# Two-layer graph network with gathered edge messages, windowed sums and normalisation

A Trainium2 kernel in raw Bass, and a series of changes to it. Each change is traced through the code, then its result is given.

The kernel runs two message-passing layers over 200000 edges, cut into 391 groups of 512 edges, and normalises the 12500 node rows after each layer. In the first layer the pool engine gathers source rows into an eight-slot ring `edge`, PE transposes them and runs a two-matrix edge network, ScalarE moves results out of PSUM, the high part of each message among them, and DVE builds one-hot windows and writes the low part of each message. PE then sums messages into 48-node windows with `msg` and `hot`, and DVE adds each window into `acc`. Some rows are selected on chip by products with `at_place` instead of being gathered. Each engine runs its own unrolled step loop, and counting semaphores such as `trans`, `awin`, `pre`, `msgp`, `high`, `msg` and `seg` order the engines.

## The inputs

The reference program's inputs, by name, type and shape:

~~~text
x: float32 [12500, 48]
src: int32 [200000]
dst: int32 [200000]
edge_attr_32: float32 [200000, 32]
edge_attr_48: float32 [200000, 48]
L0_gnn_W1: float32 [128, 128]
L0_gnn_b1: float32 [128]
L0_gnn_W2: float32 [128, 48]
L0_gnn_b2: float32 [48]
L1_gnn_eps: float32 [1]
~~~

## The kernel

This version passes the check below. Parts that the changes do not touch are left out, as marked.

~~~python
import math
from contextlib import ExitStack
import concourse.bass as bass
from concourse import mybir
F32 = mybir.dt.float32
F32R = mybir.dt.float32r
I32 = mybir.dt.int32
U32 = mybir.dt.uint32
ALU = mybir.AluOpType
ACT = mybir.ActivationFunctionType
AX = mybir.AxisListType
N = 12500
D = 48
DE = 32
H = 128
E = 200000
P = 128
TILES = 4
GE = P * TILES
UNROLL = 4
WIN = 48
GROUPS = -(-E // GE)
ITERS = -(-GROUPS // UNROLL)
LAST = GROUPS - 1 - (ITERS - 1) * UNROLL
SLOTS = ITERS * UNROLL
EPAD = SLOTS * GE
HALVES = SLOTS // 2
CHUNKS = 10
CN = N // CHUNKS
CB = 10
NP = CN // CB
PAIRS = SLOTS // 2
PARTS = 2
RING = 8
TALL = P // 2
SUMS = 2 * D + 1
MSGW = 100
HB = CB // 2
PIECES = 2 * CHUNKS
EARLY = CHUNKS - 1
NORM_ITER = ITERS - 1 - 2 * EARLY
ACCW = P * ITERS
XROWS = N + 1
TROWS = -(-(XROWS + P) // P) * P
NORM_EPS = 1e-5
PLACED = 3
BANKS = 4
SPLIT_X = 8
FIRST_PICK, LAST_PICK = SPLIT_X + PIECES // 4 + 1, 2 * ITERS - 3
SPLIT_X1 = LAST_PICK
LAST_HALVES = ((EARLY - 1, 1), (EARLY, 1))
ROUND = 1.5 * 2 ** 23
FIRST = 4
LISTED, SPLITS = 3, 4
SRC_AT = PIECES * HB * D - SLOTS * TILES
def plan(rates, last_group):
    picks, units, done, begun = [], {}, 0, None
    for s, rate in rates:
        units[s] = []
        for n in range(math.ceil(done), math.ceil(done + rate)):
            at, end = s + (n - done) / rate, s + (n + 1 - done) / rate
            if n % CHUNKS == 0:
                begun = at
            units[s].append((n // CHUNKS, n % CHUNKS))
            if n % CHUNKS == CHUNKS - 1:
                select = math.ceil(end - 0.38)
                picks.append((select + 1, math.floor(begun - 1.9), select))
        done += rate
    kept = [p for p in picks if p[0] <= last_group]
    return kept, {s: [(q, c) for q, c in u if q < len(kept)] for s, u in units.items()}
def thirds_of(products):
    n = len(products)
    return [n * k // 3 - 1 for k in (1, 2, 3)] if n >= 3 else []
def plan_pairs(first, last):
    picks, units = [], {}
    for s in range(first, last, 4):
# ... lines 77 to 84 left out
AHEAD = 2
PLAN0, PRODUCTS0 = plan_pairs(FIRST_PICK, LAST_PICK)
PICK0_OF = {group: q for q, (group, _, _) in enumerate(PLAN0)}
PLAN, PRODUCTS = plan([(s, 10 if s < 0 else 8 if s < UNROLL * NORM_ITER else 7) for s in range(-AHEAD, GROUPS)], GROUPS - 1)
PICK_OF = {group: q for q, (group, _, _) in enumerate(PLAN)}
THIRDS0 = {u[k] for u in PRODUCTS0.values() for k in thirds_of(u)}
THIRDS = {u[k] for s, u in PRODUCTS.items() if s >= 0 for k in thirds_of(u)}
# ... lines 92 to 95 left out
def build(nc, x, xT, src_tiles, dst_tiles, dst_groups, e32, e48, w1, w2, b1, b2, eps, ident, iota, center, normed,
          src_rows, src_columns, places, earlier, spare, out):
    ctx = ExitStack()
    with ctx:
        def sb(name, shape, dt=F32):
            return ctx.enter_context(nc.sbuf_tensor(name, shape, dt))
        def pb(name, shape, dt=F32):
            return ctx.enter_context(nc.psum_tensor(name, shape, dt))
        def sem(name):
            return ctx.enter_context(nc.semaphore(name))
        def sems(name, n):
            return [sem(f"{name}{k}") for k in range(n)]
        rows_dram = nc.dram_tensor("rows_dram", (SLOTS, P), F32, kind="Internal").ap()
        x1_dram = nc.dram_tensor("x1_dram", (N, D), F32, kind="Internal").ap()
        table = [nc.dram_tensor(f"table{n}_dram", (TROWS, D), F32, kind="Internal").ap() for n in range(2)]
# ... lines 111 to 132 left out
        rel = sb("rel", [P, SLOTS, TILES])
        dst_t = rel[:, :, :].rearrange("p g t -> p (g t)").bitcast(I32)
        idx = sb("idx", [P, 2, TILES], U32)
        edge = sb("edge", [P, RING, TILES, P])
        hot = sb("hot", [P, UNROLL, TILES, WIN], F32R)
        x_win = sb("x_win", [P, UNROLL, TALL])
        w_edge = sb("w_edge", [P, UNROLL, H])
        edgeT = sb("edgeT", [P, UNROLL, GE])
        hT = sb("hT", [H, 2, GE])
        by_slot = edgeT[:, :, :].rearrange("p u e -> p (u e)")
        e48_sb = by_slot[:, GE:GE + UNROLL * TILES * D].rearrange("p (u t f) -> p u t f", u=UNROLL, t=TILES)
        pre1 = by_slot[:, GE + UNROLL * TILES * D:GE + 2 * UNROLL * TILES * D].rearrange("p (u t f) -> p u t f", u=UNROLL, t=TILES)
        msg = sb("msg", [P, UNROLL, TILES, MSGW], F32R)
        places_sb = sb("places_sb", [NP, CHUNKS])
        at_place = sb("at_place", [NP, PLACED, CHUNKS, P], F32R)
        place_row = sb("place_row", [NP, PLACED, P])
        col_place = sb("col_place", [P, SLOTS])
        spread = col_place[0:ITERS, :].rearrange("p (q c) -> p q c", c=UNROLL)
        col_rest = sb("col_rest", [P, SLOTS])
# ... lines 152 to 215 left out
        s_listed = sem("s_listed")
        s_rows_x = sem("s_rows_x")
        s_turned = sem("s_turned")
        s_rows = sem("s_rows")
        s_rows_dram = sem("s_rows_dram")
        s_rel = sem("s_rel")
        s_dst_again = sem("s_dst_again")
        N_CONST = 17
        def layer_sems(n):
            per_slot = {"edges": 2 if n else RING // 2, "rows": RING, "row": PLACED, **({} if n else {"window": UNROLL})}
            counts = ("onehot", "awin", "stat", "trans", "edgeT", "pre", "h", "msgp", "sum", "high", "msg", "seg", "acc",
                      "parts", "zeroed", "places", "third", "ten", "picked", "staged", "nodes",
                      "resid", "square", "var", "std", "rstd", "norm")
            return {**{w: sems(f"s{n}_{w}", k) for w, k in per_slot.items()}, **{w: sem(f"s{n}_{w}") for w in counts}}
        def general_sems(n):
            counts = ("zeroed", "table", "idx", "edges", "dst", "rows", "trans", "edgeT", "pre", "h", "msgp", "sum",
                      "msg", "row", "same", "merged", "addend", "added", "step")
            return {w: sem(f"g{n}_{w}") for w in counts}
        S0, S1 = layer_sems(0), layer_sems(1)
        G0, G1 = general_sems(0), general_sems(1)
        block = ctx.enter_context(nc.Block())
        def wait_group(eng, s, i, u, back=0):
            if UNROLL * i + u - back < 0:
                return
            eng.wait_ge(s, i * UNROLL + (u - back + 1))
        def wait_count(eng, s, h, per, n):
            if isinstance(h, int) and per * h + n <= 0:
                return
            eng.wait_ge(s, h * per + n)
        def peeled(eng, body, count):
            body(0)
            with eng.Fori(1, count) as i:
                body(i)
        def chunk_of(i):
            late = i - NORM_ITER
            return divmod(late, 2) if 0 <= late < 2 * EARLY else None
        def layer(body, tail):
            for g in range(GROUPS + tail):
                i, u = divmod(g, UNROLL)
                body(i, u, chunk_of(i), chunk_of(i - 1))
        def layer_by_pairs(body):
            for p in range(HALVES + 3):
                body(p)
        def pair(p):
            return [g for g in (2 * p, 2 * p + 1) if p >= 0 and g < GROUPS]
        def wait_for(eng, s, g):
            if g >= 0:
                eng.wait_ge(s, g + 1)
        def piece_at(p, back):
            if p - back == 2 * ITERS - 5:
                return EARLY - 1, 1
            late = (p - back) // 2 - NORM_ITER
            return divmod(late, 2) if (p - back) % 2 == 0 and 0 <= late < 2 * EARLY - 1 else None
        def is_group(i, u):
            return 0 <= i * UNROLL + u < GROUPS
        def number(piece, after=0):
            return piece[0] * 2 + (piece[1] + after)
        def gathered(S, g):
            return TILES - 1 if g in (PICK_OF if S is S1 else PICK0_OF) else TILES
        def landed(S, g):
            return 16 * sum(gathered(S, k) for k in range(g % RING, g + 1, RING))
        def turns(q):
            return q // PLACED + 1
        def groups_of(i):
            return range(LAST + 1 if last_iteration(i) else UNROLL)
        def first_iteration(i):
            return isinstance(i, int) and i == 0
        def last_iteration(i):
            return isinstance(i, int) and i == ITERS - 1
# ... lines 285 to 299 left out
        def one(t, piece):
            return t[:, bass.ds(number(piece), 1)]
        def nodes_in_psum(piece):
            bank = ps_early if piece in LAST_HALVES else ps_nodes
            return bank[0:NP, 0:HB * D].unsqueeze(1)
        def chunks_of(nodes):
            return nodes.rearrange("p (c h) n -> p c (h n)", h=2)
        def by_chunk(sums):
            return sums[:, 0:N].rearrange("d (c n) -> d c n", c=CHUNKS)
        def by_node(dram):
            return dram.rearrange("(c p k) f -> p c (k f)", c=CHUNKS, p=NP)
        def store_chunk(sp, n, c):
            S, dram, nodes, done = ((S0, x1_dram, feats, s_x1), (S1, out, resid, s_out))[n]
            sp.wait_ge(S["norm"], number((c, 1), 1))
            sp.dma_start(by_node(dram)[:, bass.ds(c, 1)], chunks_of(nodes)[:, bass.ds(c, 1)]).then_inc(done, 16)
        @block.sync
        def _(sp):
            def load_e32(done, half, slot):
                sp.dma_start(edge[:, slot:slot + 2, :, 2 * D:P].rearrange("p g t f -> p (g t) f"),
                             e32[bass.ds(half, 1), :, :].rearrange("a p (t f) -> (a p) t f", f=DE)).then_inc(done, 16)
            def load_e48(done, half, slot):
                sp.dma_start(e48_sb[:, slot:slot + 2, :, :].rearrange("p g t f -> p (g t f)"),
                             e48[bass.ds(half, 1), :, :].rearrange("a p n -> (a p) n")).then_inc(done, 16)
            first = FIRST * UNROLL * TILES
            sp.dma_start(src_all[:, 0:first], src_tiles[:, 0:first]).then_inc(s_first_src, 16)
            sp.dma_start(dst_g, dst_groups).then_inc(s_dst_g, 16)
            sp.dma_start(dst_t, dst_tiles).then_inc(s_dst_t, 16)
            held = []
            def load_row(S, q, group):
                if q >= PLACED:
                    sp.wait_ge(S["places"], q - PLACED + 1)
                sp.dma_start(place_row[:, q % PLACED, :], rows_dram[group:group + 1, :].to_broadcast([NP, P])).then_inc(S["row"][q % PLACED], 16)
            def load_rows(steps):
                for q, (group, find, _) in enumerate(PLAN):
                    if find in steps:
                        load_row(S1, q, group)
            starts = []
            def loads0(p):
                i = p // 2
                if p % 2 == 0:
                    starts[:] = first_nodes(sp, held, "first", i)
                if p == 2 * LISTED + 6:
                    sp.wait_ge(s_rows, 1)
                    sp.dma_start(rows_dram.rearrange("(k p) e -> p k e", k=SPLITS), rows_sb.rearrange("p (k e) -> p k e", k=SPLITS)
                                 ).then_inc(s_rows_dram, 16)
                    sp.wait_ge(s_rows_dram, 16)
                for q, (group, find, _) in enumerate(PLAN0):
                    if find == p:
                        load_row(S0, q, group)
                wait_for(sp, S0["trans"], 2 * p - RING + 1)
                load_e32(S0["edges"][p % (RING // 2)], p, 2 * p % RING)
                wait_for(sp, S0["awin"], p - 2)
                for g in pair(p):
                    sp.dma_start(x_win[0:D, g % UNROLL, 0:WIN], xT[:, bass.ds(starts[g % UNROLL], WIN)]).then_inc(S0["window"][g % UNROLL], 16)
                if p in (4, 6):
                    for k in range(CHUNKS // 2 * (p // 2 - 2), CHUNKS // 2 * (p // 2 - 1)):
                        sp.dma_start(chunks_of(feats)[:, k:k + 1], by_node(x[0:N, :])[:, k:k + 1]).then_inc(s_rows_x, 16)
                stored = i - NORM_ITER - 6
                if p % 2 == 1 and stored >= 0 and stored % 2 == 0:
                    store_chunk(sp, 0, stored // 2)
            def loads1(i, c):
                if first_iteration(i):
                    sp.wait_ge(S0["pre"], GROUPS)
                for h in range(2):
                    wait_group(sp, S1["sum"], i, 2 * h + 1, back=UNROLL)
                    load_e48(S1["edges"][h], i * 2 + h, 2 * h)
                    if not first_iteration(i):
# ... lines 367 to 373 left out
            def loads_and_stores():
                for i in range(1, ITERS):
                    stored = i - NORM_ITER - 3
                    loads1(i, stored // 2 if stored >= 0 and stored % 2 == 0 else None)
            def windowed():
                for p in range(3):
                    loads0(p)
                sp.wait_ge(s_set, 2)
                for c in range(CHUNKS):
                    sp.dma_start(by_chunk(acc[0:D, :])[:, bass.ds(c, 1), :], by_chunk(xT)[:, bass.ds(c, 1), :]).then_inc(s_xT, 16)
                first = FIRST * UNROLL * TILES
                sp.dma_start(src_all[:, first:], src_tiles[:, first:]).then_inc(s_src, 16)
                for p in range(3, HALVES):
                    loads0(p)
                sp.wait_ge(S0["places"], len(PLAN0))
                load_rows(range(-UNROLL, -1))
                loads1(0, None)
                loads_and_stores()
                store_chunk(sp, 1, EARLY - 1)
                store_chunk(sp, 1, EARLY)
                sp.wait_ge(s_x1, 16 * CHUNKS)
                sp.wait_ge(s_out, 16 * CHUNKS)
# ... lines 396 to 423 left out
        def _(pool):
            def gather(cols, rows_of, index, done):
                pool.indirect_dma_start(out=cols, out_offset=None, in_=rows_of,
                                        in_offset=bass.IndirectOffsetOnAxis(ap=index, axis=0)).then_inc(done, 16)
            def src_of(i, u, t):
                return src_all[:, (i * UNROLL + u) * TILES + t:(i * UNROLL + u) * TILES + t + 1]
            def thirds_before(products, step):
                return sum(len(thirds_of(u)) for s, u in products.items() if 0 <= s < step)
            def in_step(g, k):
                p = g // 2 - 2
                if k == 0:
                    wait_for(pool, S0["awin"], p)
                elif k == 1:
                    wait_for(pool, S0["msgp"], 2 * p - 4)
                elif k < 4:
                    wait_for(pool, S0["pre"], 2 * p - 4 + k)
                elif k < 7 and p >= 0 and thirds_of(PRODUCTS0.get(p, ())):
                    pool.wait_ge(S0["third"], thirds_before(PRODUCTS0, p) + k - 3)
            def in_thirds(g, t):
                step = g - 4
                if step >= 0 and t < 3 and thirds_of(PRODUCTS.get(step, ())):
                    pool.wait_ge(S1["third"], thirds_before(PRODUCTS, step) + t + 1)
            def gathers(S, rows_of, read, i):
                for u in groups_of(i):
                    g = i * UNROLL + u
                    wait_for(pool, S[read], g - RING)
                    for t in range(gathered(S, g)):
                        if S is S0:
                            in_step(g, g % 2 * TILES + t)
                        else:
                            in_thirds(g, t)
                        pool.sem_inc(s_passed, 1)
                        gather(edge[:, g % RING, t, D:2 * D], rows_of, src_of(i, u, t), S["rows"][g % RING])
            pool.wait_ge(s_first_src, 16)
            gathers(S0, x, "trans", 0)
            def windowed():
                def others(S, rows_of, read):
                    for i in range(1, ITERS):
                        if S is S0 and i == FIRST:
                            pool.wait_ge(s_src, 16)
                        gathers(S, rows_of, read, i)
                others(S0, x, "trans")
                pool.wait_ge(s_x1, 16 * CHUNKS)
                gathers(S1, x1_dram, "sum", 0)
                others(S1, x1_dram, "sum")
            def general_layer(G, n):
                def steps(h):
                    for u in range(2):
                        pool.wait_ge(G["idx"], h * 16 + 16)
                        wait_count(pool, G["dst"], h, 2, u + 1)
                        pool.sem_inc(s_passed, 1)
                        for t in range(TILES):
# ... lines 476 to 478 left out
                        for t in range(TILES):
                            wait_count(pool, G["addend"], h, 2 * TILES, u * TILES + t + 1)
                            pool.sem_inc(s_passed, 1)
                            pool.indirect_dma_start(out=table[n], in_=addend[:, :], in_offset=None, compute_op=ALU.add,
                                                    out_offset=bass.IndirectOffsetOnAxis(ap=target[:, :], axis=0),
                                                    ).then_inc(G["added"], 16)
                pool.wait_ge(G["table"], 16)
                peeled(pool, steps, HALVES)
            def general():
                for u in range(UNROLL):
                    pool.wait_ge(S0["rows"][u], 16 * TILES)
                general_layer(G0, 0)
                pool.wait_ge(s_x1, 16 * CHUNKS)
                general_layer(G1, 1)
            by_width(pool, general, windowed)
        @block.scalar
        def _(act):
            act.dma_start(ident_sb[:, :], ident).then_inc(s_ident, 16)
            act.dma_start(normed_sb[:, :], normed).then_inc(s_normed, 16)
            for dst, src in ((iota_sb[:, :], iota), (w2_sb[:, :], w2), (b1_sb[:, :], b1),
                             (places_sb[:, :], places), (b2_sb[:, :], b2.to_broadcast([P, D])), (res_scale[:, :], eps.to_broadcast([P, 1])),
                             *((c[k * D:(k + 1) * D, :], center) for c in (center0, center1) for k in range(2)), (w_full[:, :], w1), (earlier_sb[:, :], earlier),
                             (spare_sb[:, :], spare)):
                act.dma_start(dst, src).then_inc(s_const, 16)
            for u in range(UNROLL):
                act.dma_start(w_edge[D:P, u, :], w1[D:P, :]).then_inc(s_const, 16)
            act.wait_ge(s_const, 16 * N_CONST)
            def squares(S, slot, centred):
                nc.scalar.activation(square[:, slot:slot + 1, :], centred, ACT.Square).then_inc(S["square"], 1)
            def deviations(S, c):
                act.wait_ge(S["var"], number(c, 1))
                nc.scalar.activation(one(std, c), one(var, c), ACT.Sqrt, bias=norm_eps[0:NP, :], scale=1.0 / D).then_inc(S["std"], 1)
            def squares_of_sums(n, S, c):
                act.wait_ge(S["resid" if n else "nodes"], number(c, 1))
                squares(S, c[1], one(resid, c) if n else nodes_in_psum(c))
            def stage(S, i, c):
                act.wait_ge(S["acc"], i * UNROLL)
                nc.scalar.activation(staged[:, :].unsqueeze(1), by_chunk(acc[0:SUMS, :])[:, bass.ds(c, 1), :], ACT.Copy).then_inc(S["staged"], 1)
            def steps0(p):
                for g in pair(p):
                    wait_for(act, S0["trans"], g)
                    nc.scalar.activation(edgeT[:, g % UNROLL, :], ps_t[g % 2][:, :], ACT.Copy).then_inc(S0["edgeT"], 1)
                for g in pair(p - 2):
                    wait_for(act, S0["msgp"], pair(p - 2)[-1])
                    wait_for(act, S0["seg"], g - UNROLL)
                    nc.scalar.activation(msg[:, g % UNROLL, :, 0:D], ps_m[:, g % 2, :, :], ACT.Copy).then_inc(S0["high"], 1)
                if piece_at(p, 5) is not None:
                    deviations(S0, piece_at(p, 5))
                for g in pair(p - 1):
                    wait_for(act, S0["pre"], g)
                    nc.scalar.activation(hT[:, g % 2, :], ps_h[g % 2][:, :], ACT.Relu, bias=b1_sb[:, :]).then_inc(S0["h"], 1)
                c = piece_at(p, 3)
                if c is not None and c[1] == 0:
                    stage(S0, (p - 3) // 2, c[0])
                if piece_at(p, 4) is not None:
                    squares_of_sums(0, S0, piece_at(p, 4))
                if p == 2 * LISTED + 3:
                    act.wait_ge(s_turned, 1)
                    nc.scalar.activation(rows_sb, ps_rows, ACT.Copy).then_inc(s_rows, 1)
            def steps1(i, u, c, before):
                if before is not None and u == 1:
                    squares_of_sums(1, S1, before)
                if is_group(i, u):
                    wait_group(act, S1["sum"], i, u)
                    nc.scalar.activation(msg[:, u, :, 0:D], pre1[:, u, :, :], ACT.Relu).then_inc(S1["high"], 1)
                if c is not None and c[1] == 0 and u == 2:
                    stage(S1, i, c[0])
                if before is not None and u == 2:
                    deviations(S1, before)
            def windowed():
                for n, S in ((0, S0), (1, S1)):
                    if n == 0:
                        layer_by_pairs(steps0)
                        act.wait_ge(S0["msg"], GROUPS)
                        nc.scalar.activation(ps_iota, iota_sb[:, :], ACT.Copy).then_inc(s_iota, 1)
                    else:
                        layer(steps1, 0)
                    for h in range(2):
                        squares_of_sums(n, S, (EARLY, h))
                    for h in range(2):
                        deviations(S, (EARLY, h))
            def norm(S):
                for m in range(PIECES + 1):
                    if m < PIECES:
                        if m >= 2:
                            act.wait_ge(S["var"], m - 1)
                        act.wait_ge(S["resid"], m + 1)
                        squares(S, m % 2, one(resid, divmod(m, 2)))
                    if m >= 1:
                        deviations(S, divmod(m - 1, 2))
            def general_steps0(h):
                for u in range(2):
                    wait_count(act, G0["trans"], h, 2, u + 1)
                    nc.scalar.activation(edgeT[:, 0, :], ps_t[0][:, :], ACT.Copy).then_inc(G0["edgeT"], 1)
                    wait_count(act, G0["pre"], h, 2, u + 1)
                    nc.scalar.activation(hT[:, 0, :], ps_h[0][:, :], ACT.Relu, bias=b1_sb[:, :]).then_inc(G0["h"], 1)
            def general_steps1(h):
                for u in range(2):
                    wait_count(act, G1["sum"], h, 2, u + 1)
                    nc.scalar.activation(pre1[:, 1, :, :], pre1[:, 0, :, :], ACT.Relu).then_inc(G1["msg"], 1)
            def general():
                peeled(act, general_steps0, HALVES)
                norm(S0)
                peeled(act, general_steps1, HALVES)
                norm(S1)
            act.wait_ge(s_set, 1)
            nc.scalar.activation(root_eps[:, :], norm_eps[:, :], ACT.Sqrt).then_inc(s_table, 1)
            act.wait_ge(s_table, 1)
            by_width(act, general, windowed)
        @block.tensor
        def _(pe):
# ... lines 590 to 597 left out
            def sum_messages(S, g):
                if S is S1 and g % 2 == 0:
                    wait_for(pe, S["acc"], g - 1)
                wait_for(pe, S["msg"], g)
                for t in range(TILES):
                    last = nc.tensor.matmul(ps_s[g % 2], lhsT=msg[:, g % UNROLL, t, 0:SUMS], rhs=hot[:, g % UNROLL, t, :],
                                            start=(t == 0), stop=(t == TILES - 1))
                last.then_inc(S["seg"], 1)
            def output_layer(g):
                wait_for(pe, S0["h"], g)
                for t in range(TILES):
                    last = nc.tensor.matmul(ps_m[:, g % 2, t, :], lhsT=hT[:, g % 2, t * P:(t + 1) * P], rhs=w2_sb[:, :],
                                            start=True, stop=True)
                last.then_inc(S0["msgp"], 1)
            def turn_places():
                n = SLOTS // SPLITS
# ... lines 614 to 616 left out
                last.then_inc(s_turned, 1)
            def transposes(g):
                pe.wait_ge(S0["rows"][g % RING], landed(S0, g))
                for t in range(TILES):
                    if t == 1:
                        pe.wait_ge(S0["window"][g % UNROLL], 16 * (g // UNROLL) + 16)
                    last = nc.tensor.transpose(ps_t[g % 2][:, t * P:(t + 1) * P], edge[:, g % RING, t, :], ident_sb[:, :])
                last.then_inc(S0["trans"], 1)
            def edges_there(p):
                pe.wait_ge(S0["edges"][p % (RING // 2)], 16 * (p // (RING // 2)) + 16)
            def steps0(p):
                if pair(p):
                    if p < 3:
                        edges_there(p)
                    if not PRODUCTS0.get(p - 1):
                        wait_for(pe, S0["onehot"], pair(p)[-1])
                    wait_for(pe, S0["edgeT"], 2 * p - 1)
                    for g in pair(p):
                        transposes(g)
                    wait_for(pe, *((S0["stat"], 2 * p - 1) if p < 4 else (S0["acc"], 2 * p - 7)))
                    first = 2 * p % UNROLL
                    nc.tensor.matmul(ps_as[:, 0:H], lhsT=x_win[:, first:first + 2, :].rearrange("d g n -> d (g n)"), rhs=w_full[:, :],
                                     start=True, stop=True).then_inc(S0["awin"], 1)
                else:
                    wait_for(pe, S0["acc"], 2 * p - 7)
                for g in pair(p - 3):
                    sum_messages(S0, g)
                for g in pair(p - 2):
                    output_layer(g)
                if p >= 2 and pair(p + 1):
                    edges_there(p + 1)
                for g in pair(p - 1):
                    wait_for(pe, S0["edgeT"], g)
                    if p < 4:
                        wait_for(pe, S0["stat"], g)
                    nc.tensor.matmul(ps_h[g % 2][:, :], lhsT=w_edge[:, g % UNROLL, :], rhs=edgeT[:, g % UNROLL, :],
                                     start=True, stop=True).then_inc(S0["pre"], 1)
                if p == FIRST_PICK:
                    pe.wait_ge(S0["parts"], PARTS * PIECES)
                products = PRODUCTS0.get(p, ())
                pick_rows(S0, products[:-1], [ps_early])
                if products:
                    wait_for(pe, S0["onehot"], pair(p + 1)[-1])
                pick_rows(S0, products[-1:], [ps_early])
                if p == 2 * LISTED + 2:
                    turn_places()
                c = piece_at(p, 4)
                if c is not None:
                    pe.wait_ge(S0["staged"], c[0] + 1)
                    if c == (EARLY - 1, 1):
                        pe.wait_ge(S0["picked"], 2 * len(PLAN0))
                    elif c != (0, 0):
                        pe.wait_ge(S0["norm"], number(c))
                    to_nodes(S0, staged, c)
# ... lines 671 to 704 left out
            def windowed():
                layer_by_pairs(steps0)
                last_to_nodes(S0)
                pe.wait_ge(S0["parts"], 2 * PARTS * PIECES)
                for step in range(-AHEAD, 0):
                    pick_rows(S1, PRODUCTS[step], ps_picked)
                layer(steps1, 2)
                last_to_nodes(S1)
# ... lines 713 to 736 left out
            def general_steps1(h):
                for u in range(2):
                    merge_tiles(G1, h, u)
            def general():
                pe.wait_ge(s_known, 2)
                peeled(pe, general_steps0, HALVES)
                peeled(pe, general_steps1, HALVES)
            by_width(pe, general, windowed)
        @block.vector
        def _(dve):
            def linked(s):
                count = [0]
                def link(ins):
                    count[0] += 1
                    ins.then_inc(s, 1)
                    dve.wait_ge(s, count[0])
# ... lines 753 to 788 left out
            def list_places(step):
# ... lines 790 to 799 left out
                else:
                    nc.vector.tensor_tensor(col_rest[:, :], col_rest[:, :], src_col, ALU.add).then_inc(s_listed, 1)
            def onehots(g, rows, numbers):
                return nc.vector.tensor_tensor(rows, numbers.unsqueeze(1).to_broadcast([P, TILES, WIN]),
                                               rel[:, g:g + 1, :].rearrange("p g t -> p (g t)").unsqueeze(2)
                                               .to_broadcast([P, TILES, WIN]), ALU.is_equal)
            starts, held = [], []
            def accumulate(S, g):
                if g % UNROLL == 0:
                    starts[:] = first_nodes(dve, held, S["acc"].name, g // UNROLL)
                first = starts[g % UNROLL]
                if S is S1 or g % 2 == 1:
                    wait_for(dve, S["acc"], g - 1)
                if S is S1 and g % 2 == 0:
                    wait_for(dve, S["seg"], min(g + 1, GROUPS - 1))
                nc.vector.tensor_tensor(acc[0:SUMS, bass.ds(first, WIN)], acc[0:SUMS, bass.ds(first, WIN)], ps_s[g % 2], ALU.add).then_inc(S["acc"], 1)
            def low_part(S, g):
                slot = g % UNROLL
                high = msg[:, slot, :, 0:D].bitcast(F32)
                if S is S0:
                    nc.vector.tensor_tensor(msg[:, slot, :, D:2 * D], ps_m[:, g % 2, :, :], high, ALU.subtract).then_inc(S["msg"], 1)
                else:
                    nc.vector.scalar_tensor_tensor(msg[:, slot, :, D:2 * D], pre1[:, slot, :, :], 0.0, high, ALU.max, ALU.subtract).then_inc(S["msg"], 1)
            def offset_messages(p):
                for g in pair(p):
                    onehots(g, hot[:, g % UNROLL, :, :], iota_sb[:, :])
                if pair(p):
                    wait_for(dve, S0["high"], pair(p)[-1])
                for q, (_, find, _) in enumerate(PLAN0):
                    if find == p + 2:
                        find_places(S0, q)
                for g in pair(p):
                    low_part(S0, g)
            def place_windows(p):
                if not pair(p - 3):
                    wait_for(dve, S0["awin"], p)
                for g in pair(p):
                    nc.vector.tensor_copy(w_edge[0:WIN, g % UNROLL, :], ps_a[g % 2]).then_inc(S0["stat"], 1)
            def zero_sums(read, c, pieces=1):
                dve.wait_ge(read, c * pieces + pieces)
                nc.vector.tensor_copy(by_chunk(acc[0:SUMS, :])[:, bass.ds(c, 1), :], zeros[0:SUMS, :].unsqueeze(1).to_broadcast([SUMS, 1, CN])).then_inc(S0["zeroed"], 1)
            def steps0(p):
                for q, (_, _, select) in enumerate(PLAN0):
                    if select == p:
                        select_rows(S0, PLAN0, q, [ps_early])
                if p == 3:
                    dve.wait_ge(s_xT, 16 * CHUNKS)
                if pair(p - 3):
                    wait_for(dve, S0["seg"], pair(p - 3)[-1])
                if pair(p):
                    place_windows(p)
                for g in pair(p - 3):
                    accumulate(S0, g)
                if 2 * LISTED <= p < 2 * LISTED + 2:
                    for step in range(2):
                        list_places(2 * (p - 2 * LISTED) + step)
                for g in pair(p + 1):
                    onehots(g, edge[:, g % RING, :, 0:WIN], iota_sb[:, :]).then_inc(S0["onehot"], 1)
                if p == 0:
                    nc.vector.memset(acc[0:SUMS, 0:N], 0.0).then_inc(s_set, 1)
                if piece_at(p, 6) is not None:
                    divide(S0, piece_at(p, 6), in_psum(piece_at(p, 6)), feats)
                offset_messages(p - 2)
                if SPLIT_X <= p < SPLIT_X + PIECES // 4:
                    dve.wait_ge(s_rows_x, 16 * CHUNKS)
                    for m in range(4 * (p - SPLIT_X), 4 * (p - SPLIT_X) + 4):
                        split(divmod(m, 2), 0)
                c = piece_at(p, 4)
                if c is not None and c[1] == 1:
                    zero_sums(S0["staged"], c[0])
                if piece_at(p, 5) is not None:
                    sum_squares(S0, piece_at(p, 5))
                for m in range(2 * EARLY):
                    if p == (2 * ITERS + 1 if m == 2 * EARLY - 1 else max(SPLIT_X1 + m // 5, 2 * (NORM_ITER + m) + 6)):
                        split(divmod(m, 2), PIECES)
            def find_places(S, q):
                dve.wait_ge(S["row"][q % PLACED], 16 * turns(q))
                nc.vector.tensor_tensor(at_place[:, q % PLACED, :, :], place_row[:, q % PLACED, :].unsqueeze(1).to_broadcast([NP, CHUNKS, P]),
                                        ps_places.unsqueeze(2).to_broadcast([NP, CHUNKS, P]), ALU.is_equal).then_inc(S["places"], 1)
            def select_rows(S, picks, q, banks):
                group = picks[q][0]
                if q > 0:
                    dve.wait_ge(S["picked"], 2 * q)
                dve.wait_ge(S["ten"], q + 1)
                nc.vector.scalar_tensor_tensor(picked[:, :, :].rearrange("p f k -> p k f"),
                                               iota_sb[:, 0:CB].unsqueeze(2).to_broadcast([P, CB, D]),
                                               col_rest[:, group:group + 1], banks[q % len(banks)].rearrange("p (k f) -> p k f", f=D),
                                               ALU.is_equal, ALU.mult).then_inc(S["picked"], 1)
                dve.wait_ge(S["picked"], 2 * q + 1)
                nc.vector.tensor_reduce(edge[:, group % RING, TILES - 1, D:2 * D], picked[:, :, :], AX.X, ALU.add).then_inc(S["picked"], 1)
            def picks_of_step(step):
                for q, (_, _, select) in enumerate(PLAN):
                    if select == step:
                        select_rows(S1, PLAN, q, ps_picked)
                for q, (_, find, _) in enumerate(PLAN):
                    if find == step:
                        find_places(S1, q)
            def steps1(i, u, c, before):
                if is_group(i, u):
                    if i * UNROLL + u in PICK_OF:
                        dve.wait_ge(S1["picked"], 2 * PICK_OF[i * UNROLL + u] + 2)
                    if u % 2 == 0:
                        dve.wait_ge(S1["edges"][u // 2], i * 16 + 16)
                    g = i * UNROLL + u
                    dve.wait_ge(S1["rows"][g % RING], landed(S1, g))
                    nc.vector.tensor_tensor(pre1[:, u, :, :], edge[:, g % RING, :, D:2 * D], e48_sb[:, u, :, :], ALU.add).then_inc(S1["sum"], 1)
                if is_group(i, u + 1):
                    onehots(g + 1, hot[:, (u + 1) % UNROLL, :, :], ps_iota)
                if u % 2 == 0:
                    for back in (2, 1):
                        if is_group(i, u - back):
                            accumulate(S1, i * UNROLL + u - back)
                if is_group(i, u):
                    wait_for(dve, S1["high"], g)
                    low_part(S1, g)
                picks_of_step(i * UNROLL + u)
                if before is not None and u == 0:
                    add_residual(S1, before)
                if before is not None and u == 2:
                    sum_squares(S1, before)
                if before is not None and u == 3:
                    divide(S1, before, in_resid(before), resid)
            def as_nodes(t):
                return t.rearrange("p c (k f) -> p (c k) f", f=D)
            def flat(t):
                return t.rearrange("p c k -> p (c k)")
            def over_features(t):
                return flat(t).unsqueeze(2).to_broadcast([NP, HB, D])
# ... lines 928 to 931 left out
            def sum_squares(S, c):
                dve.wait_ge(S["square"], number(c, 1))
                nc.vector.tensor_reduce(flat(one(var, c)), as_nodes(square[:, c[1]:c[1] + 1, :]), AX.X, ALU.add).then_inc(S["var"], 1)
# ... lines 935 to 939 left out
            def in_psum(c):
                return as_nodes(nodes_in_psum(c))
            def in_resid(c):
                return as_nodes(one(resid, c))
            def split(c, done_before):
                x1, done = one(feats, c), S0["parts"]
                part = [x1_parts[:, bass.ds(c[0], 1), a, c[1] * HB * D:(c[1] + 1) * HB * D] for a in range(PARTS)]
                if done_before:
                    dve.wait_ge(S0["norm"], number(c, 1))
                nc.vector.tensor_scalar(part[0], x1, 0.0, None, ALU.add).then_inc(done, 1)
                dve.wait_ge(done, (done_before + number(c)) * PARTS + 1)
                nc.vector.tensor_tensor(part[1], x1, part[0].bitcast(F32), ALU.subtract).then_inc(done, 1)
            def windowed():
                for g in pair(0):
                    onehots(g, edge[:, g % RING, :, 0:WIN], iota_sb[:, :]).then_inc(S0["onehot"], 1)
                layer_by_pairs(steps0)
                dve.wait_ge(s_iota, 1)
                onehots(0, hot[:, 0, :, :], ps_iota)
                for h in range(2):
                    sum_squares(S0, (EARLY, h))
                for h in range(2):
                    divide(S0, (EARLY, h), in_psum((EARLY, h)), feats)
                picks_of_step(-4)
                for h in range(2):
                    split((EARLY, h), PIECES)
                picks_of_step(-3)
                picks_of_step(-2)
                zero_sums(S0["nodes"], EARLY, 2)
                picks_of_step(-1)
                dve.wait_ge(S0["zeroed"], CHUNKS)
                layer(steps1, 2)
                for h in range(2):
                    add_residual(S1, (EARLY, h))
                for h in range(2):
                    sum_squares(S1, (EARLY, h))
                for h in range(2):
                    divide(S1, (EARLY, h), in_resid((EARLY, h)), resid)
# ... lines 977 to 1040 left out
def kernel(**inputs):
# ... lines 1042 to 1046 left out
    def padded_rows(a, rows, fill):
        out = np.full((rows,) + a.shape[1:], fill, a.dtype)
        out[:a.shape[0]] = a
        return out
    def by_halves(a):
        f = a.shape[1]
        a = padded_rows(a, EPAD, 0).reshape(HALVES, 2, P, TILES * f)
        return np.ascontiguousarray(a.transpose(0, 2, 1, 3)).reshape(HALVES, P, 2 * TILES * f)
    def by_tiles(a, fill):
        a = padded_rows(a, EPAD, fill).reshape(SLOTS, P, TILES)
        return np.ascontiguousarray(a.transpose(1, 0, 2)).reshape(P, SLOTS * TILES)
    picked_src = np.ascontiguousarray(by_tiles(src, 0).reshape(P, PAIRS, 2, TILES)[:, :, 1, TILES - 1])
    arrays = {
# ... lines 1060 to 1072 left out
        "iota": np.tile(np.arange(WIN, dtype=np.float32), (P, 1)),
# ... lines 1074 to 1082 left out
    args = [nc.dram_tensor(k, a.shape, mybir.dt.from_np(a.dtype), kind="ExternalInput").ap() for k, a in arrays.items()]
    out = nc.dram_tensor("out", (N, D), F32, kind="ExternalOutput").ap()
# ... lines 1085 to 1087 left out
~~~

## The check

Each version is built for the chip and then run in the instruction-level simulator with its race detector on. The run must end, and the outputs must be finite and agree with the reference within bounds. A version can fail by a data race (a PSUM bank conflict among them), a semaphore race, a deadlock, NaN or inf, wrong values, a read of memory that it has not written, or a refusal by the build. The simulator fills memory that was never written with NaN and refuses most reads of bytes that still belong to an earlier tile.

## Change 1, to the kernel above

~~~diff
--- before.py
+++ after.py
@@ -446,7 +446,8 @@
             def gathers(S, rows_of, read, i):
                 for u in groups_of(i):
                     g = i * UNROLL + u
-                    wait_for(pool, S[read], g - RING)
+                    if S is S1:
+                        wait_for(pool, S[read], g - RING)
                     for t in range(gathered(S, g)):
                         if S is S0:
                             in_step(g, g % 2 * TILES + t)
@@ -520,13 +521,14 @@
                     nc.scalar.activation(edgeT[:, g % UNROLL, :], ps_t[g % 2][:, :], ACT.Copy).then_inc(S0["edgeT"], 1)
                 for g in pair(p - 2):
                     wait_for(act, S0["msgp"], pair(p - 2)[-1])
-                    wait_for(act, S0["seg"], g - UNROLL)
                     nc.scalar.activation(msg[:, g % UNROLL, :, 0:D], ps_m[:, g % 2, :, :], ACT.Copy).then_inc(S0["high"], 1)
                 if piece_at(p, 5) is not None:
                     deviations(S0, piece_at(p, 5))
                 for g in pair(p - 1):
                     wait_for(act, S0["pre"], g)
                     nc.scalar.activation(hT[:, g % 2, :], ps_h[g % 2][:, :], ACT.Relu, bias=b1_sb[:, :]).then_inc(S0["h"], 1)
+                for g in pair(p - 1):
+                    nc.scalar.activation(hot[:, g % UNROLL, :, :], edge[:, g % RING, :, 0:WIN], ACT.Copy)
                 c = piece_at(p, 3)
                 if c is not None and c[1] == 0:
                     stage(S0, (p - 3) // 2, c[0])
@@ -821,8 +823,6 @@
                 else:
                     nc.vector.scalar_tensor_tensor(msg[:, slot, :, D:2 * D], pre1[:, slot, :, :], 0.0, high, ALU.max, ALU.subtract).then_inc(S["msg"], 1)
             def offset_messages(p):
-                for g in pair(p):
-                    onehots(g, hot[:, g % UNROLL, :, :], iota_sb[:, :])
                 if pair(p):
                     wait_for(dve, S0["high"], pair(p)[-1])
                 for q, (_, find, _) in enumerate(PLAN0):
@@ -878,8 +878,6 @@
                                         ps_places.unsqueeze(2).to_broadcast([NP, CHUNKS, P]), ALU.is_equal).then_inc(S["places"], 1)
             def select_rows(S, picks, q, banks):
                 group = picks[q][0]
-                if q > 0:
-                    dve.wait_ge(S["picked"], 2 * q)
                 dve.wait_ge(S["ten"], q + 1)
                 nc.vector.scalar_tensor_tensor(picked[:, :, :].rearrange("p f k -> p k f"),
                                                iota_sb[:, 0:CB].unsqueeze(2).to_broadcast([P, CB, D]),
~~~

The first layer's `hot` becomes a ScalarE copy of one-hots in `edge`, and waits on `trans` for S0 gathers, on `seg` before `msg` copies and on `picked` in `select_rows` go. Two things are to be checked: whether each `hot` write falls between `sum_messages`' read of the slot's old group and of its new one, and whether `in_step` holds each gather until its `edge` slot was transposed.

In step p ScalarE copies `hot` for `pair(p - 1)` after `wait_for(act, S0["pre"], g)`. PE issues `sum_messages` for `pair(p - 3)`, the old owners g - 4, before those `pre` matmuls, and matmuls complete in program order (the Trainium skill, "TensorE: Matmul & The Clock Gate"). PE reads the new owners in step p + 2 after `msg`, which DVE counts after `high`; ScalarE issues that `high` copy in step p + 1, behind the `hot` copy in a strict FIFO. `msgp` covers the `msg` overwrite, because `output_layer` follows `sum_messages`. DVE rewrites the copied one-hots in `edge` for g + 8 only after its wait for `seg` of g.

For even g, `in_step` at k = 0 waits for g // 2 - 1 counts of `awin`. That matmul is in PE step g // 2 - 2, two steps after the transposes of g - 8 and g - 7. Group 8 waits for 3, and group 9 stands behind it.

In S1 a picked group's own `picked` wait precedes the next selection. In S0 the reduction precedes that step's `onehot` counts, which PE awaits before its last product.

Verdict: it passes the check.

Result: the version passed the check.

## Change 2, on top of change 1

This one passes the check and is taken as given; a later change starts from it.

~~~diff
--- before.py
+++ after.py
@@ -63,7 +63,7 @@
                 begun = at
             units[s].append((n // CHUNKS, n % CHUNKS))
             if n % CHUNKS == CHUNKS - 1:
-                select = math.ceil(end - 0.38)
+                select = math.ceil(end + 0.62)
                 picks.append((select + 1, math.floor(begun - 1.9), select))
         done += rate
     kept = [p for p in picks if p[0] <= last_group]
@@ -453,7 +453,6 @@
                             in_step(g, g % 2 * TILES + t)
                         else:
                             in_thirds(g, t)
-                        pool.sem_inc(s_passed, 1)
                         gather(edge[:, g % RING, t, D:2 * D], rows_of, src_of(i, u, t), S["rows"][g % RING])
             pool.wait_ge(s_first_src, 16)
             gathers(S0, x, "trans", 0)
@@ -874,6 +873,8 @@
                         split(divmod(m, 2), PIECES)
             def find_places(S, q):
                 dve.wait_ge(S["row"][q % PLACED], 16 * turns(q))
+                if S is S1 and q >= PLACED:
+                    dve.wait_ge(S["ten"], q - PLACED + 1)
                 nc.vector.tensor_tensor(at_place[:, q % PLACED, :, :], place_row[:, q % PLACED, :].unsqueeze(1).to_broadcast([NP, CHUNKS, P]),
                                         ps_places.unsqueeze(2).to_broadcast([NP, CHUNKS, P]), ALU.is_equal).then_inc(S["places"], 1)
             def select_rows(S, picks, q, banks):
~~~

## Change 3, on top of change 2

~~~diff
--- before.py
+++ after.py
@@ -873,8 +873,6 @@
                         split(divmod(m, 2), PIECES)
             def find_places(S, q):
                 dve.wait_ge(S["row"][q % PLACED], 16 * turns(q))
-                if S is S1 and q >= PLACED:
-                    dve.wait_ge(S["ten"], q - PLACED + 1)
                 nc.vector.tensor_tensor(at_place[:, q % PLACED, :, :], place_row[:, q % PLACED, :].unsqueeze(1).to_broadcast([NP, CHUNKS, P]),
                                         ps_places.unsqueeze(2).to_broadcast([NP, CHUNKS, P]), ALU.is_equal).then_inc(S["places"], 1)
             def select_rows(S, picks, q, banks):
~~~

`find_places` no longer waits on `S1["ten"]` before writing a reused slot of `at_place`. Two things are to be checked: whether every `find_places` for pick `q` follows, by another wait, the last product of pick `q - PLACED` that reads the same `at_place` slot, and whether `select_rows`' own `ten` wait comes early enough in DVE order to supply that.

`PLACED` is 3, so picks 0 and 3 share slot 0 of `at_place`. `plan` puts pick 0's ten products in step -2 and starts pick 3 at 1.25, which makes pick 3's find step floor(1.25 - 1.9) = -1. `find_places` for pick 3 waits only for 16 * 2 on `S1["row"][0]`. SP loads that row after one `places` count, which is DVE's own increment and says nothing of PE. The `zero_sums(S0["nodes"], EARLY, 2)` ahead of it waits on first-layer nodes, and PE issues `last_to_nodes(S0)` before its `pick_rows(S1, ...)`.

Pick 0 ends at -1, so its selection falls at ceil(-1 + 0.62) = 0. Its `dve.wait_ge(S["ten"], q + 1)` therefore runs in `picks_of_step(0)`, inside `layer(steps1, 2)`. The find of pick 3 runs in `picks_of_step(-1)`, before the layer begins.

No wait on PE's products stands between them. DVE may overwrite slot 0 of `at_place` while PE still multiplies by pick 0's mask, an unordered write after read.

Verdict: it fails with a data race.

Result: the version failed with a data race.

~~~text
RaceCondition: Single-core race (core 0)
WRITE(at_place) without proper synchronization with prior op READ(at_place) which is PE instruction #8067, but this WRITE is only synchronized with PE instructions through #8065.
Prior Instruction I-30191 :  PE Matmult out=[dt.float32@ps_h0_set:[[512, 128], [1, 480]]] in=[dt.float32r@x1_parts_set+480:[[9600, 125], [1, 480]], dt.float32r@at_place_set:[[3840, 125], [1, 128]]] start_tensor_calc=False stop_tensor_calc=False tile_size=(128, 128) tile_position=(0, 0) 
Current Instruction I-45238 : DVE TensorTensor wait:S[s1_row0]>=32 out=[dt.float32r@at_place_set:[[3840, 125], [1, 1280]]] in=[dt.float32@place_row_set:[[384, 125], [0, 10], [1, 128]], dt.float32@ps_out_set+384:[[394, 125], [1, 10], [0, 128]]] op=AluOpType.is_equal  update:S[s1_places]++1
~~~

## Change 4, to the kernel above

~~~diff
--- before.py
+++ after.py
@@ -139,6 +139,7 @@
         w_edge = sb("w_edge", [P, UNROLL, H])
         edgeT = sb("edgeT", [P, UNROLL, GE])
         hT = sb("hT", [H, 2, GE])
+        e32_sb = sb("e32_sb", [P, 2, 2 * TILES * DE])
         by_slot = edgeT[:, :, :].rearrange("p u e -> p (u e)")
         e48_sb = by_slot[:, GE:GE + UNROLL * TILES * D].rearrange("p (u t f) -> p u t f", u=UNROLL, t=TILES)
         pre1 = by_slot[:, GE + UNROLL * TILES * D:GE + 2 * UNROLL * TILES * D].rearrange("p (u t f) -> p u t f", u=UNROLL, t=TILES)
@@ -222,8 +223,8 @@
         s_dst_again = sem("s_dst_again")
         N_CONST = 17
         def layer_sems(n):
-            per_slot = {"edges": 2 if n else RING // 2, "rows": RING, "row": PLACED, **({} if n else {"window": UNROLL})}
-            counts = ("onehot", "awin", "stat", "trans", "edgeT", "pre", "h", "msgp", "sum", "high", "msg", "seg", "acc",
+            per_slot = {"edges": 2, "rows": RING, "row": PLACED, **({} if n else {"window": UNROLL})}
+            counts = ("onehot", "copied", "awin", "stat", "trans", "edgeT", "pre", "h", "msgp", "sum", "high", "msg", "seg", "acc",
                       "parts", "zeroed", "places", "third", "ten", "picked", "staged", "nodes",
                       "resid", "square", "var", "std", "rstd", "norm")
             return {**{w: sems(f"s{n}_{w}", k) for w, k in per_slot.items()}, **{w: sem(f"s{n}_{w}") for w in counts}}
@@ -317,6 +318,8 @@
             def load_e32(done, half, slot):
                 sp.dma_start(edge[:, slot:slot + 2, :, 2 * D:P].rearrange("p g t f -> p (g t) f"),
                              e32[bass.ds(half, 1), :, :].rearrange("a p (t f) -> (a p) t f", f=DE)).then_inc(done, 16)
+            def load_flat(half):
+                sp.dma_start(e32_sb[:, half % 2, :], e32[bass.ds(half, 1), :, :].rearrange("a p n -> (a p) n")).then_inc(S0["edges"][half % 2], 16)
             def load_e48(done, half, slot):
                 sp.dma_start(e48_sb[:, slot:slot + 2, :, :].rearrange("p g t f -> p (g t f)"),
                              e48[bass.ds(half, 1), :, :].rearrange("a p n -> (a p) n")).then_inc(done, 16)
@@ -346,8 +349,8 @@
                 for q, (group, find, _) in enumerate(PLAN0):
                     if find == p:
                         load_row(S0, q, group)
-                wait_for(sp, S0["trans"], 2 * p - RING + 1)
-                load_e32(S0["edges"][p % (RING // 2)], p, 2 * p % RING)
+                wait_for(sp, S0["copied"], p - 2)
+                load_flat(p)
                 wait_for(sp, S0["awin"], p - 2)
                 for g in pair(p):
                     sp.dma_start(x_win[0:D, g % UNROLL, 0:WIN], xT[:, bass.ds(starts[g % UNROLL], WIN)]).then_inc(S0["window"][g % UNROLL], 16)
@@ -452,7 +455,6 @@
                             in_step(g, g % 2 * TILES + t)
                         else:
                             in_thirds(g, t)
-                        pool.sem_inc(s_passed, 1)
                         gather(edge[:, g % RING, t, D:2 * D], rows_of, src_of(i, u, t), S["rows"][g % RING])
             pool.wait_ge(s_first_src, 16)
             gathers(S0, x, "trans", 0)
@@ -514,6 +516,13 @@
             def stage(S, i, c):
                 act.wait_ge(S["acc"], i * UNROLL)
                 nc.scalar.activation(staged[:, :].unsqueeze(1), by_chunk(acc[0:SUMS, :])[:, bass.ds(c, 1), :], ACT.Copy).then_inc(S["staged"], 1)
+            def copy_edges(p):
+                if 0 <= p < HALVES:
+                    first = 2 * p % RING
+                    act.wait_ge(S0["edges"][p % 2], 16 * (p // 2) + 16)
+                    wait_for(act, S0["trans"], 2 * p - RING + 1)
+                    nc.scalar.activation(edge[:, first:first + 2, :, 2 * D:P], e32_sb[:, p % 2, :].rearrange("p (g t f) -> p g t f", g=2, t=TILES),
+                                         ACT.Copy).then_inc(S0["copied"], 1)
             def steps0(p):
                 for g in pair(p):
                     wait_for(act, S0["trans"], g)
@@ -527,6 +536,7 @@
                 for g in pair(p - 1):
                     wait_for(act, S0["pre"], g)
                     nc.scalar.activation(hT[:, g % 2, :], ps_h[g % 2][:, :], ACT.Relu, bias=b1_sb[:, :]).then_inc(S0["h"], 1)
+                copy_edges(p + 2)
                 c = piece_at(p, 3)
                 if c is not None and c[1] == 0:
                     stage(S0, (p - 3) // 2, c[0])
@@ -548,6 +558,8 @@
             def windowed():
                 for n, S in ((0, S0), (1, S1)):
                     if n == 0:
+                        copy_edges(0)
+                        copy_edges(1)
                         layer_by_pairs(steps0)
                         act.wait_ge(S0["msg"], GROUPS)
                         nc.scalar.activation(ps_iota, iota_sb[:, :], ACT.Copy).then_inc(s_iota, 1)
@@ -623,7 +635,7 @@
                     last = nc.tensor.transpose(ps_t[g % 2][:, t * P:(t + 1) * P], edge[:, g % RING, t, :], ident_sb[:, :])
                 last.then_inc(S0["trans"], 1)
             def edges_there(p):
-                pe.wait_ge(S0["edges"][p % (RING // 2)], 16 * (p // (RING // 2)) + 16)
+                wait_for(pe, S0["copied"], p)
             def steps0(p):
                 if pair(p):
                     if p < 3:
~~~

Edge features now load into double-buffered `e32_sb`, ScalarE copies them into `edge` and counts `copied`, and gathers drop `sem_inc(s_passed, 1)`. Two things are to be checked: whether the waits among `load_flat`, `copy_edges` and `edges_there` order every reuse of `e32_sb` and `edge` without a cycle, and whether each gather still starts only after the waits before it.

`load_flat(p)` fills half p % 2 of `e32_sb` after `wait_for(sp, S0["copied"], p - 2)`, so the copy of pair p - 2 has left that half. `copy_edges(p)` waits for 16 * (p // 2) + 16 on that half's semaphore. It also waits for 2p - 6 counts of `trans`, which covers groups 2p - 8 and 2p - 7, the old owners of its two `edge` slots. `edges_there(p)` waits for p + 1 counts of `copied` before PE transposes pair p.

Pairs 0 and 1 are copied before the layer. From step 2 on, PE step p needs p + 2 copies in its middle, and copy p + 1 comes late in ScalarE step p - 1. That step waits for `trans` of pair p - 1, `msgp` of pair p - 3 and `pre` of pair p - 2, all from PE steps up to p - 1. In PE step p `output_layer` already waits for the `h` that ScalarE counts just before that copy, so the circle stays open.

Each gather follows its `wait_for` and its `in_step` or `in_thirds` in pool order, and a semaphore wait happens on the issuing sequencer before dispatch (the Trainium skill, "DMA: Bandwidth & Descriptors"). The removed increment held nothing back.

Verdict: it passes the check.

Result: the version passed the check.

## Change 5, on top of change 1

~~~diff
--- before.py
+++ after.py
@@ -446,8 +446,7 @@
             def gathers(S, rows_of, read, i):
                 for u in groups_of(i):
                     g = i * UNROLL + u
-                    if S is S1:
-                        wait_for(pool, S[read], g - RING)
+                    wait_for(pool, S[read], g - RING)
                     for t in range(gathered(S, g)):
                         if S is S0:
                             in_step(g, g % 2 * TILES + t)
~~~

The gathers of both layers again wait on `S[read]` for the group that last used their `edge` slot. Two things are to be checked: whether the ScalarE copy into `hot`, which increments nothing, is complete before `sum_messages` reads it, and whether the restored `trans` wait can always be met by PE without gathers that come later in the pool's order.

Groups 4 and 5 form pair 2. ScalarE copies their one-hots into `hot` in step 3, after `pre` reached 5 and 6, and copies their messages in step 4, counting `high` to 6. Its queue is strict FIFO and an attached increment fires on completion (the Trainium skill, "PSUM — Partial Sum Buffer"), so `high` at 6 means both `hot` copies are done. DVE step 4 waits for `high` 6 before `low_part` counts `msg` 5 and 6, and `sum_messages(S0, 4)` in PE step 5 waits for `msg` 5. The copy needs no increment of its own, and the same chain serves every pair.

The restored wait for gather g asks for `trans` of group g - 8, counted in PE step g // 2 - 4. That step transposes groups no later than g - 7, whose gathers stand before g in pool order. The `awin` wait of `in_step` already asks for PE step g // 2 - 2, two steps further, which needs groups up to g - 3 at even g. PE therefore meets the restored count with gathers already issued.

Verdict: it passes the check.

Result: the version passed the check.

## Change 6, on top of change 4

~~~diff
--- before.py
+++ after.py
@@ -529,14 +529,14 @@
                     nc.scalar.activation(edgeT[:, g % UNROLL, :], ps_t[g % 2][:, :], ACT.Copy).then_inc(S0["edgeT"], 1)
                 for g in pair(p - 2):
                     wait_for(act, S0["msgp"], pair(p - 2)[-1])
-                    wait_for(act, S0["seg"], g - UNROLL)
                     nc.scalar.activation(msg[:, g % UNROLL, :, 0:D], ps_m[:, g % 2, :, :], ACT.Copy).then_inc(S0["high"], 1)
                 if piece_at(p, 5) is not None:
                     deviations(S0, piece_at(p, 5))
                 for g in pair(p - 1):
                     wait_for(act, S0["pre"], g)
                     nc.scalar.activation(hT[:, g % 2, :], ps_h[g % 2][:, :], ACT.Relu, bias=b1_sb[:, :]).then_inc(S0["h"], 1)
-                copy_edges(p + 2)
+                for g in pair(p - 1):
+                    nc.scalar.activation(hot[:, g % UNROLL, :, :], edge[:, g % RING, :, 0:WIN], ACT.Copy)
                 c = piece_at(p, 3)
                 if c is not None and c[1] == 0:
                     stage(S0, (p - 3) // 2, c[0])
~~~

ScalarE's `steps0` loses `copy_edges(p + 2)` and the `seg` wait before writing `msg`, and gains a copy from `edge` into `hot`. Two things are to be checked: whether `copied` still reaches every count that `load_flat` and `edges_there` wait for, and whether ScalarE's copies into `hot` are ordered against the `onehots` that DVE writes there in `offset_messages`.

`copied` is incremented only in `copy_edges`, and the calls left are `copy_edges(0)` and `copy_edges(1)`. The count stops at 2. PE steps 0 and 1 need 1 and 2 and proceed. PE step 2 opens with `edges_there(2)`, which asks for 3, and SP's `loads0(4)` asks for 3 before `load_flat(4)`.

PE parks before the transposes of groups 4 and 5, so `trans` stays at 4 and `awin` at 2. ScalarE in step 2 first waits for `trans` 5. DVE in step 2 waits in `place_windows` for `awin` 3, and the pool at group 8 also waits for `awin` 3. ScalarE has no further copy to give even if it moved, so nothing raises `copied`.

The `hot` writes hold a second fault. ScalarE copies pair 0 into `hot` in step 1, and `offset_messages(0)` would write the same slots before its `high` wait, with nothing ordering the two. That DVE call comes in step 2 behind `place_windows`, where DVE is already parked, so the deadlock is met first.

Verdict: it deadlocks.

Result: the version deadlocked.

~~~text
DeadlockException: Deadlock detected!
simulate(): machine quiescent with 25 timeline(s) still parked — deadlock:
  core 0 I-15388: parked on SemWait { wait: SyncWait { sync_type: semaphore, id: 150, ant_name: Some("s0_trans"), wait_mode: sem_ge_imm, wait_value: Some(5), wait_reg: None }, receive_overhead_ns: 8 }
  core 0 I-15390: parked on DeviceAcquire { device: Engine { engine: Activation, component: WAIT_STAGE }, role: OTHER, parts: DeviceParts { mask: 65535, mode: 0 } }
  core 0 I-15392: parked on DeviceAcquire { device: Engine { engine: Activation, component: WAIT_STAGE }, role: OTHER, parts: DeviceParts { mask: 65535, mode: 0 } }
  core 0 I-15394: parked on DeviceAcquire { device: Engine { engine: Activation, component: WAIT_STAGE }, role: OTHER, parts: DeviceParts { mask: 65535, mode: 0 } }
[cut]
~~~

## Change 7, on top of change 4

~~~diff
--- before.py
+++ after.py
@@ -558,8 +558,6 @@
             def windowed():
                 for n, S in ((0, S0), (1, S1)):
                     if n == 0:
-                        copy_edges(0)
-                        copy_edges(1)
                         layer_by_pairs(steps0)
                         act.wait_ge(S0["msg"], GROUPS)
                         nc.scalar.activation(ps_iota, iota_sb[:, :], ACT.Copy).then_inc(s_iota, 1)
~~~

The calls `copy_edges(0)` and `copy_edges(1)` ahead of ScalarE's first layer are removed. Two things are to be checked: whether the remaining `copy_edges(p + 2)` calls give `copied` the counts that `load_flat` and `edges_there` await at the start, and whether the `edge` slots of the first two pairs hold their edge features before `transposes` reads them.

With the early calls gone, the first `copy_edges` that ScalarE can reach is `copy_edges(2)` in `steps0(0)`. It stands after the loop over `pair(0)`, which begins with `wait_for(act, S0["trans"], g)` for group 0 and so asks for `trans` 1. PE's `steps0(0)` opens with `edges_there(0)`, which asks for `copied` 1 before any transpose.

ScalarE therefore waits for a transpose that PE will not issue, and PE waits for a copy that ScalarE will not issue. Both counts stay at 0. SP issues `load_flat(0)` and `load_flat(1)`, then in `loads0(2)` waits for `copied` 1 as well. DVE waits in `place_windows(0)` for `awin` 1, and the pool waits for `awin` 1 at group 4; both come from the parked PE step. No engine outside this circle raises `copied` or `trans`.

The features are a second fault: no call would write columns `2 * D:P` of `edge` slots 0 to 3 for pairs 0 and 1, so `transposes` would read unwritten bytes. PE parks before those reads, so the deadlock is met first.

Verdict: it deadlocks.

Result: the version deadlocked.

~~~text
DeadlockException: Deadlock detected!
simulate(): machine quiescent with 29 timeline(s) still parked — deadlock:
  core 0 I-15370: parked on SemWait { wait: SyncWait { sync_type: semaphore, id: 150, ant_name: Some("s0_trans"), wait_mode: sem_ge_imm, wait_value: Some(1), wait_reg: None }, receive_overhead_ns: 8 }
  core 0 I-15372: parked on DeviceAcquire { device: Engine { engine: Activation, component: WAIT_STAGE }, role: OTHER, parts: DeviceParts { mask: 65535, mode: 0 } }
  core 0 I-15374: parked on DeviceAcquire { device: Engine { engine: Activation, component: WAIT_STAGE }, role: OTHER, parts: DeviceParts { mask: 65535, mode: 0 } }
  core 0 I-15376: parked on DeviceAcquire { device: Engine { engine: Activation, component: WAIT_STAGE }, role: OTHER, parts: DeviceParts { mask: 65535, mode: 0 } }
[cut]
~~~
